# A change to a kernel

A Trainium2 kernel in Tile for eight cores. Each change is traced through the code before it is run; then its result is given, and at the end why.

## The inputs

From the reference program:

~~~python
kernel_name = 'mk_adj_resnorm_d2_adj_r2_614c04'
~~~

The reference program's inputs, by name, type and shape, before any split over the cores:

~~~text
x: bfloat16 [8, 1024, 128]
adj: bfloat16 [1024, 1024]
L0_gnn_Theta1: bfloat16 [640, 128]
L0_gnn_bias: bfloat16 [128]
L1_gnn_W: bfloat16 [128, 128]
L1_gnn_a_src: bfloat16 [128, 1]
L1_gnn_a_dst: bfloat16 [128, 1]
~~~

## The kernel

This version passes the check below.

~~~python
import concourse.bass as bass
import concourse.tile as tile
from concourse import mybir
from concourse.masks import make_identity
F32 = mybir.dt.float32
BF = mybir.dt.bfloat16
ALU = mybir.AluOpType
ACT = mybir.ActivationFunctionType
ENG = mybir.EngineType
P = 128
T = 8
N = 1024
PARTS = [(0, 3), (3, 6), (6, 8)]
ACT_S = [(5, 7), (1, 3, 5, 7), (1, 3, 5, 7)]
def input_shard_spec():
    return {"x": (("core_a", "core_b", "hbm"), None, None)}
def kernel(tc, ins, outs):
    nc = tc.nc
    x, adj = ins["x"], ins["adj"]
    theta, bias = ins["L0_gnn_Theta1"], ins["L0_gnn_bias"]
    W, a_src, a_dst = ins["L1_gnn_W"], ins["L1_gnn_a_src"], ins["L1_gnn_a_dst"]
    out = outs[0]
    mm = nc.tensor.matmul
    with (
        tc.tile_pool(name="c", bufs=1) as c,
        tc.tile_pool(name="w", bufs=3) as wk,
        tc.tile_pool(name="pt", bufs=2, space=bass.MemoryType.PSUM) as pt,
        tc.tile_pool(name="pm", bufs=5, space=bass.MemoryType.PSUM) as pm,
        tc.tile_pool(name="pd", bufs=1, space=bass.MemoryType.PSUM) as pd,
        tc.manual_schedule(engines={ENG.PE, ENG.DVE, ENG.Activation}),
    ):
        xn = c.tile([P, T, P], BF, name="xn")
        nc.sync.dma_start(out=xn[:], in_=x[0].rearrange("(p t) f -> p t f", t=T))
        th = c.tile([P, 5, P], BF, name="th")
        nc.sync.dma_start(out=th[:], in_=theta[:, :].rearrange("(k f) o -> f k o", f=P))
        A = [c.tile([P, N], BF, name=f"A{t}") for t in range(T)]
        adjv = adj[:, :].rearrange("(p t) w -> p t w", t=T)
        for t in range(T):
            nc.sync.dma_start(out=A[t][:], in_=adjv[:, t, :])
        Wt = c.tile([P, P], BF, name="Wt")
        nc.scalar.dma_start(out=Wt[:], in_=W[:, :])
        av = c.tile([P, 2], BF, name="av")
        nc.scalar.dma_start(out=av[:, 0:1], in_=a_src[:, :])
        nc.scalar.dma_start(out=av[:, 1:2], in_=a_dst[:, :])
        nc.scalar.preload_act_table_set("natural_log_exp_and_others")
        warm = c.tile([P, 512], BF, name="warm")
        nc.vector.memset(warm[:], 0.0)
        brow = c.tile([P, 4, P], BF, name="brow")
        nc.vector.memset(brow[:], 0.0)
        onr = c.tile([P, P], BF, name="onr")
        nc.vector.memset(onr[:], 0.0)
        nc.vector.memset(onr[0:1, :], 1.0)
        eps = c.tile([P, 1], F32, name="eps")
        nc.vector.memset(eps[:], 1e-5)
        ident = c.tile([P, P], BF, name="ident")
        make_identity(nc, ident[:])
        nid = c.tile([P, P], BF, name="nid")
        nc.gpsimd.tensor_scalar(nid[:], ident[:], -1.0, None, ALU.mult)
        cm = c.tile([P, P], BF, name="cm")
        nc.gpsimd.tensor_scalar(cm[:], ident[:], -1.0 / P, None, ALU.add)
        nc.gpsimd.dma_start(out=brow[0:1, :, :], in_=bias[:].unsqueeze(0).unsqueeze(0).to_broadcast([1, 4, P]))
        wps = pd.tile([P, 512], F32, name="wps", tag="d")
        def keep_warm(n):
            for _ in range(n):
                mm(wps[:], lhsT=warm[:, 0:P], rhs=warm[:], start=True, stop=True)
        keep_warm(5)
        t24 = c.tile([P, P], F32, name="t24")
        thA = c.tile([P, P], BF, name="thA")
        thB = c.tile([P, P], BF, name="thB")
        thC = c.tile([P, P], BF, name="thC")
        nc.gpsimd.tensor_add(thB[:], th[:, 1, :], th[:, 3, :])
        xT = c.tile([P, T, P], BF, name="xT")
        u = c.tile([P, T, P], BF, name="u")
        y = c.tile([P, T, P], BF, name="y")
        u_ps = [pt.tile([P, 4, P], F32, name=f"u_ps{h}", tag="t") for h in range(2)]
        mk = [c.tile([P, N], BF, name=f"mk{t}") for t in range(T)]
        mT = c.tile([P, T, T, P], BF, name="mT")
        def strided(tl, t):
            return tl[:].rearrange("p (q s) -> p q s", s=T)[:, :, t]
        def mask_tile(t):
            nc.vector.tensor_scalar(mk[t][:], A[t][:], 0.0, None, ALU.is_gt)
            nc.vector.tensor_tensor(strided(mk[t], t), strided(A[t], t), nid[:], ALU.is_gt)
        def mask_transpose(t):
            m_ps = pt.tile([P, T, P], BF, name="m_ps", tag="t")
            for s in range(T):
                nc.tensor.transpose(m_ps[:, s, :], strided(mk[t], s), ident[:])
            if t in (5, 7):
                nc.vector.tensor_copy(mT[:, :, t, :], m_ps[:])
            else:
                nc.scalar.copy(mT[:, :, t, :], m_ps[:])
        def strided_mm(h, s_, ps, rhs):
            for k in range(4):
                mm(ps[h][:, k, :], lhsT=strided(A[s_], h * 4 + k), rhs=rhs[:, s_, :], start=False, stop=(s_ == T - 1), skip_group_check=True)
        for h in range(2):
            hs = slice(h * 4, h * 4 + 4)
            xT_ps = pm.tile([P, 4, P], BF, name="xT_ps", tag="m")
            for k in range(4):
                nc.tensor.transpose(xT_ps[:, k, :], xn[:, h * 4 + k, :], ident[:])
            if h == 0:
                nc.scalar.copy(xT[:, hs, :], xT_ps[:])
            else:
                nc.vector.tensor_copy(xT[:, hs, :], xT_ps[:])
        nc.vector.tensor_add(t24[:], th[:, 2, :], th[:, 4, :])
        nc.vector.tensor_scalar(thC[:], t24[:], 2.0, None, ALU.mult)
        nc.gpsimd.tensor_sub(thA[:], th[:, 0, :], t24[:])
        y_ps = [pm.tile([P, 4, P], F32, name=f"y_ps{h}", tag="m") for h in range(2)]
        z_ps = [pm.tile([P, 4, P], F32, name=f"z_ps{h}", tag="m") for h in range(2)]
        Wx = c.tile([P, P], BF, name="Wx")
        wT = c.tile([P, P], BF, name="wT")
        wa = c.tile([P, 2], BF, name="wa")
        wp = pm.tile([P, 2, P], F32, name="wp", tag="m")
        keep_warm(1)
        mm(wp[:, 0, :], lhsT=cm[:], rhs=Wt[:], start=True, stop=True)
        mm(wp[:, 1, :], lhsT=Wt[:], rhs=cm[:], start=True, stop=True)
        keep_warm(1)
        for h in range(2):
            hs = slice(h * 4, h * 4 + 4)
            for k in range(4):
                mm(u_ps[h][:, k, :], lhsT=xT[:, h * 4 + k, :], rhs=thC[:], start=(k == 0), stop=True, skip_group_check=True)
            if h == 0:
                nc.scalar.copy(u[:, hs, :], u_ps[h][:])
            else:
                nc.vector.tensor_copy(u[:, hs, :], u_ps[h][:])
        for k in range(T):
            mm(y_ps[k // 4][:, k % 4, :], lhsT=xT[:, k, :], rhs=thB[:], start=(k % 4 == 0), stop=False, skip_group_check=True)
        nc.scalar.copy(wT[:], wp[:, 1, :])
        nc.scalar.copy(Wx[:], wp[:, 0, :])
        for h in range(2):
            mm(z_ps[h][:], lhsT=onr[:], rhs=brow[:], start=True, stop=False, skip_group_check=True)
        def hop1(s_):
            strided_mm(0, s_, y_ps, u)
            strided_mm(1, s_, y_ps, u)
        def zinit(h):
            for k in range(4):
                mm(z_ps[h][:, k, :], lhsT=xT[:, h * 4 + k, :], rhs=thA[:], start=False, stop=False, skip_group_check=True)
        for s in range(T):
            hop1(s)
            mask_tile(s)
            if s == 1:
                zinit(0)
                zinit(1)
            if s == 2:
                wa_ps = pt.tile([P, 2], F32, name="wa_ps", tag="t")
                mm(wa_ps[:], lhsT=wT[:], rhs=av[:], start=True, stop=True)
                nc.vector.tensor_copy(wa[:], wa_ps[:])
            if 3 <= s < 7:
                mask_transpose(s - 3)
        nc.scalar.copy(y[:, 0:4, :], y_ps[0][:])
        nc.vector.tensor_copy(y[:, 4:8, :], y_ps[1][:])
        mask_transpose(4)
        r = c.tile([P, T, P], BF, name="r")
        rT = c.tile([P, T, P], BF, name="rT")
        xp = c.tile([P, T, P], BF, name="xp")
        R = c.tile([P, T, P], BF, name="R")
        dR = c.tile([P, T, P], BF, name="dR")
        hv = c.tile([P, T, P + 1], BF, name="hv")
        chv = c.tile([P, T, P + 1], BF, name="chv")
        q = c.tile([P, T], F32, name="q")
        v = c.tile([P, T], F32, name="v")
        vr = c.tile([P, T], F32, name="vr")
        cq = c.tile([P, T], F32, name="cq")
        nb = c.tile([P, T], F32, name="nb")
        rs = c.tile([P, T], F32, name="rs")
        Rc = c.tile([P, T], BF, name="Rc")
        Rf = c.tile([P, T], F32, name="Rf")
        ee = c.tile([P, T, 2], F32, name="ee")
        def hop2(h, s0, s1):
            for s in range(s0, s1):
                for k in range(4):
                    mm(z_ps[h][:, k, :], lhsT=strided(A[s], h * 4 + k), rhs=y[:, s, :], start=False, stop=(s == T - 1), skip_group_check=True)
        def stats(src, nt, rs_ap):
            st = wk.tile([P, nt, 6], F32, name="st", tag="st")
            mv = wk.tile([P, nt, 2], F32, name="mv", tag="mv")
            for k in range(nt):
                nc.vector.bn_stats(st[:, k, :], src(k))
            for k in range(nt):
                nc.vector.bn_aggr(mv[:, k, :], st[:, k, :])
            nc.scalar.activation(rs_ap, mv[:, :, 1], ACT.Ln, bias=eps[:])
            nc.scalar.activation(rs_ap, rs_ap, ACT.Exp, scale=-0.5)
            return mv
        def ln1_r(h):
            hs = slice(h * 4, h * 4 + 4)
            nc.vector.scalar_tensor_tensor(r[:, hs, :], z_ps[h][:], 0.0, xn[:, hs, :], ALU.max, ALU.add)
        def ln1_a(h):
            hs = slice(h * 4, h * 4 + 4)
            tp = pt.tile([P, 4, P], BF, name="tp", tag="t")
            for k in range(4):
                nc.tensor.transpose(tp[:, k, :], r[:, h * 4 + k, :], ident[:])
            nc.scalar.copy(rT[:, hs, :], tp[:])
            stats(lambda k: r[:, h * 4 + k, :], 4, rs[:, hs])
        e_ps, h_ps = {}, {}
        def ln1_e(h):
            e_ps[h] = pt.tile([P, 4, 2], F32, name="e_ps", tag="t")
            for k in range(4):
                mm(e_ps[h][:, k, :], lhsT=rT[:, h * 4 + k, :], rhs=wa[:], start=True, stop=True)
            h_ps[h] = pm.tile([P, 4, P], F32, name="h_ps", tag="m")
            for k in range(4):
                mm(h_ps[h][:, k, :], lhsT=rT[:, h * 4 + k, :], rhs=Wx[:], start=True, stop=True)
        def ln1_ee(h):
            hs = slice(h * 4, h * 4 + 4)
            nc.vector.tensor_tensor(ee[:, hs, :], e_ps[h][:], rs[:, hs].unsqueeze(2).to_broadcast([P, 4, 2]), ALU.mult)
            nc.scalar.activation(Rc[:, hs], ee[:, hs, 0], ACT.Exp, scale=0.8)
            nc.scalar.activation(v[:, hs], ee[:, hs, 1], ACT.Exp)
            nc.scalar.activation(q[:, hs], ee[:, hs, 1], ACT.Exp, scale=-0.8)
        def ln1_R(h):
            hs = slice(h * 4, h * 4 + 4)
            R_ps = pm.tile([P, 4, P], F32, name="R_ps", tag="m")
            for k in range(4):
                mm(R_ps[:, k, :], lhsT=Rc[:, h * 4 + k:h * 4 + k + 1].to_broadcast([P, P]), rhs=ident[:], start=True, stop=True)
            nc.scalar.copy(R[:, hs, :], R_ps[:])
            nc.scalar.copy(hv[:, hs, 0:P], h_ps[h][:])
        def ln1_small(h):
            hs = slice(h * 4, h * 4 + 4)
            nc.vector.tensor_tensor(vr[:, hs], v[:, hs], rs[:, hs], ALU.mult)
            with nc.allow_low_precision(reason="bf16 matmul operand"):
                nc.vector.reciprocal(hv[:, hs, P:P + 1], rs[:, hs].unsqueeze(2))
            nc.vector.tensor_tensor(cq[:, hs], q[:, hs], vr[:, hs], ALU.mult)
            nc.vector.tensor_scalar(nb[:, hs], cq[:, hs], -1.0, None, ALU.mult)
            for k in (1, 3):
                t = h * 4 + k
                nc.gpsimd.tensor_scalar(chv[:, t, :], hv[:, t, :], cq[:, t:t + 1], None, ALU.mult)
        def ln1_d(h):
            hs = slice(h * 4, h * 4 + 4)
            nc.vector.tensor_copy(Rf[:, hs], Rc[:, hs])
            for k in range(4):
                t = h * 4 + k
                nc.vector.tensor_scalar(dR[:, t, :], ident[:], Rf[:, t:t + 1], None, ALU.mult)
        def ln1_x(h):
            for k in range(4):
                t = h * 4 + k
                nc.gpsimd.tensor_scalar(xp[:, t, :], r[:, t, :], rs[:, t:t + 1], None, ALU.mult)
        hop2(0, 0, 4)
        hop2(1, 0, 4)
        hop2(0, 4, 8)
        ln1_r(0)
        hop2(1, 4, 7)
        ln1_a(0)
        hop2(1, 7, 8)
        ln1_r(1)
        mask_transpose(5)
        keep_warm(1)
        ln1_e(0)
        ln1_ee(0)
        ln1_a(1)
        keep_warm(1)
        mask_transpose(6)
        ln1_R(0)
        ln1_small(0)
        keep_warm(1)
        ln1_e(1)
        mask_transpose(7)
        ln1_ee(1)
        keep_warm(2)
        ln1_d(0)
        ln1_R(1)
        ln1_small(1)
        ln1_x(0)
        ln1_d(1)
        ln1_x(1)
        ats = {}
        def attend(part, i0, i1, act):
            nt = i1 - i0
            at = pm.tile([P, 3, P + 1], F32, name="at_ps", tag="m")
            ats[part] = at
            dve = [s for s in range(T) if s not in act]
            cps, prs = {}, {}
            def cmm(s):
                cps[s] = pt.tile([P, nt, P], F32, name="cp", tag="t")
                for k in range(nt):
                    mm(cps[s][:, k, :], lhsT=strided(mk[i0 + k], s), rhs=dR[:, i0 + k, :], start=True, stop=True)
            def dmax(s):
                prs[s] = wk.tile([P, nt, P], BF, name="pr", tag="pr")
                nc.vector.tensor_scalar(prs[s][:], R[:, i0:i1, :], q[:, s:s + 1], vr[:, s:s + 1], ALU.max, ALU.mult)
            def attn(lt, rhs, first=False, last=False):
                for k in range(nt):
                    mm(at[:, k, :], lhsT=lt(k), rhs=rhs, start=(first and k == 0), stop=last, skip_group_check=True)
            order = []
            di, ai = list(dve), list(act)
            for j in range(T):
                if di and (len(ai) == 0 or len(di) >= len(ai)):
                    order.append(di.pop(0))
                else:
                    order.append(ai.pop(0))
            for s in act[:2]:
                cmm(s)
            for s in dve[:2]:
                dmax(s)
            nd = na = 2
            for j, s in enumerate(order):
                last = j == T - 1
                pp = wk.tile([P, nt, P], BF, name="pp", tag=("pa" if s in act else "pp"))
                if s in act:
                    nc.scalar.activation(pp[:], cps[s][:], ACT.Relu, scale=vr[:, s:s + 1], bias=nb[:, s:s + 1])
                    attn(lambda k: mT[:, s, i0 + k, :], chv[:, s, :], first=(j == 0))
                    attn(lambda k: pp[:, k, :], hv[:, s, :], last=last)
                    if na < len(act):
                        cmm(act[na])
                        na += 1
                else:
                    nc.vector.tensor_tensor(pp[:], prs[s][:], mT[:, s, i0:i1, :], ALU.mult)
                    if nd < len(dve):
                        dmax(dve[nd])
                        nd += 1
                    attn(lambda k: pp[:, k, :], hv[:, s, :], first=(j == 0), last=last)
        def epilogue(part, i0, i1):
            nt = i1 - i0
            at = ats[part]
            rd = wk.tile([P, nt], F32, name="rd", tag="rd")
            nc.vector.reciprocal(rd[:], at[:, 0:nt, P])
            g = wk.tile([P, nt, P], BF, name="g", tag="g")
            E = wk.tile([P, nt, P], BF, name="E", tag="E")
            G = wk.tile([P, nt, P], BF, name="G", tag="G")
            nc.vector.tensor_tensor(g[:], at[:, 0:nt, 0:P], rd[:].unsqueeze(2).to_broadcast([P, nt, P]), ALU.mult)
            nc.scalar.activation(E[:], g[:], ACT.Exp)
            nc.vector.tensor_scalar(G[:], g[:], 0.0, None, ALU.max)
            nc.vector.tensor_scalar(E[:], E[:], 1.0, None, ALU.min)
            na = (nt + 1) // 2
            r2 = [pm.tile([P, n, P], F32, name="r2", tag="m") for n in (na, nt - na)]
            for b, (k0, k1) in enumerate(((0, na), (na, nt))):
                mm(r2[b][:], lhsT=ident[:], rhs=xp[:, i0 + k0:i0 + k1, :], start=True, stop=False)
                mm(r2[b][:], lhsT=ident[:], rhs=G[:, k0:k1, :], start=False, stop=False)
            for b, (k0, k1) in enumerate(((0, na), (na, nt))):
                mm(r2[b][:], lhsT=ident[:], rhs=E[:, k0:k1, :], start=False, stop=True)
            src = lambda k: r2[0][:, k, :] if k < na else r2[1][:, k - na, :]
            rs2 = wk.tile([P, nt], F32, name="rs2", tag="rs2")
            nm2 = wk.tile([P, nt], F32, name="nm2", tag="nm2")
            mv = stats(src, nt, rs2[:])
            nc.vector.scalar_tensor_tensor(nm2[:], mv[:, :, 0], -1.0, rs2[:], ALU.mult, ALU.mult)
            ot = c.tile([P, nt, P], BF, name=f"ot{part}")
            for k in range(nt):
                if k < na:
                    nc.scalar.activation(ot[:, k, :], src(k), ACT.Identity, scale=rs2[:, k:k + 1], bias=nm2[:, k:k + 1])
                else:
                    nc.vector.tensor_scalar(ot[:, k, :], src(k), rs2[:, k:k + 1], nm2[:, k:k + 1], ALU.mult, ALU.add)
            every = c.tile([P, 8, nt, P], BF, name=f"every{part}")
            with tc.collective(replica_groups=[list(range(8))], shared_outs=[every[:]], sems=1) as cc:
                (recv,) = cc.sems
                inc = cc.remote_dma_broadcast_einops(every[:], ot[:], remote_sem=recv, repeat="R p t f -> S p R t f")
                cc.wait_inc(recv, inc, acquire=[every[:]])
            ov = out[:, :, :].rearrange("b (p t) f -> p b t f", t=T)
            for b in range(2):
                nc.sync.dma_start(out=ov[:, 4 * b:4 * b + 4, i0:i1, :], in_=every[:, 4 * b:4 * b + 4, :, :])
        for part, (i0, i1) in enumerate(PARTS):
            attend(part, i0, i1, ACT_S[part])
            if part > 0:
                epilogue(part - 1, *PARTS[part - 1])
        epilogue(len(PARTS) - 1, *PARTS[-1])
~~~

## The check

Each version is built for the chip and then run in the instruction-level simulator with its race detector on. The run must end, and the outputs must be finite and agree with the reference within bounds. A version can fail by a data race, a semaphore race, a deadlock, NaN or inf, wrong values, a read of memory that it has not written, or a refusal by the build. The simulator fills memory that was never written with NaN and refuses most reads of bytes that still belong to an earlier tile. Tile gives a tile its slot at its first write; tiles of one tag take their slots in the order in which the code first writes them, while other ready work may be reordered; a deadlock over slots is found when the kernel is built.

## Change 1, to the kernel above

~~~diff
--- before.py
+++ after.py
@@ -11,7 +11,8 @@
 T = 8
 N = 1024
 PARTS = [(0, 3), (3, 6), (6, 8)]
-ACT_S = [(5, 7), (1, 3, 5, 7), (1, 3, 5, 7)]
+ACT_S = [(3, 5, 7), (1, 3, 5, 6, 7), (1, 3, 5, 7)]
+CQ = (1, 3, 5, 6, 7)
 def input_shard_spec():
     return {"x": (("core_a", "core_b", "hbm"), None, None)}
 def kernel(tc, ins, outs):
@@ -59,8 +60,8 @@
         cm = c.tile([P, P], BF, name="cm")
         nc.gpsimd.tensor_scalar(cm[:], ident[:], -1.0 / P, None, ALU.add)
         nc.gpsimd.dma_start(out=brow[0:1, :, :], in_=bias[:].unsqueeze(0).unsqueeze(0).to_broadcast([1, 4, P]))
-        wps = pd.tile([P, 512], F32, name="wps", tag="d")
         def keep_warm(n):
+            wps = pd.tile([P, 512], F32, name="wps", tag="d")
             for _ in range(n):
                 mm(wps[:], lhsT=warm[:, 0:P], rhs=warm[:], start=True, stop=True)
         keep_warm(5)
@@ -77,15 +78,18 @@
         mT = c.tile([P, T, T, P], BF, name="mT")
         def strided(tl, t):
             return tl[:].rearrange("p (q s) -> p q s", s=T)[:, :, t]
-        def mask_tile(t):
+        def mask_gt(t):
             nc.vector.tensor_scalar(mk[t][:], A[t][:], 0.0, None, ALU.is_gt)
+        def mask_diag(t):
             nc.vector.tensor_tensor(strided(mk[t], t), strided(A[t], t), nid[:], ALU.is_gt)
-        def mask_transpose(t):
-            m_ps = pt.tile([P, T, P], BF, name="m_ps", tag="t")
+        def mask_transpose(t, eng):
+            m_ps = (pt.tile([P, T, P], BF, name="m_ps", tag="t") if t < 3 else pd.tile([P, T, P], BF, name="m_psd", tag="d"))
             for s in range(T):
                 nc.tensor.transpose(m_ps[:, s, :], strided(mk[t], s), ident[:])
-            if t in (5, 7):
+            if eng == "v":
                 nc.vector.tensor_copy(mT[:, :, t, :], m_ps[:])
+            elif eng == "p":
+                nc.gpsimd.tensor_copy(mT[:, :, t, :], m_ps[:])
             else:
                 nc.scalar.copy(mT[:, :, t, :], m_ps[:])
         def strided_mm(h, s_, ps, rhs):
@@ -135,19 +139,22 @@
                 mm(z_ps[h][:, k, :], lhsT=xT[:, h * 4 + k, :], rhs=thA[:], start=False, stop=False, skip_group_check=True)
         for s in range(T):
             hop1(s)
-            mask_tile(s)
-            if s == 1:
+            mask_gt(s)
+            if s:
+                mask_diag(s - 1)
+            if s == 0:
                 zinit(0)
+            if s == 2:
                 zinit(1)
-            if s == 2:
+            if s == 4:
                 wa_ps = pt.tile([P, 2], F32, name="wa_ps", tag="t")
                 mm(wa_ps[:], lhsT=wT[:], rhs=av[:], start=True, stop=True)
                 nc.vector.tensor_copy(wa[:], wa_ps[:])
-            if 3 <= s < 7:
-                mask_transpose(s - 3)
         nc.scalar.copy(y[:, 0:4, :], y_ps[0][:])
         nc.vector.tensor_copy(y[:, 4:8, :], y_ps[1][:])
-        mask_transpose(4)
+        mask_diag(T - 1)
+        mask_transpose(0, "s")
+        mask_transpose(1, "v")
         r = c.tile([P, T, P], BF, name="r")
         rT = c.tile([P, T, P], BF, name="rT")
         xp = c.tile([P, T, P], BF, name="xp")
@@ -181,13 +188,17 @@
         def ln1_r(h):
             hs = slice(h * 4, h * 4 + 4)
             nc.vector.scalar_tensor_tensor(r[:, hs, :], z_ps[h][:], 0.0, xn[:, hs, :], ALU.max, ALU.add)
-        def ln1_a(h):
+        def ln1_t(h):
             hs = slice(h * 4, h * 4 + 4)
             tp = pt.tile([P, 4, P], BF, name="tp", tag="t")
             for k in range(4):
                 nc.tensor.transpose(tp[:, k, :], r[:, h * 4 + k, :], ident[:])
             nc.scalar.copy(rT[:, hs, :], tp[:])
-            stats(lambda k: r[:, h * 4 + k, :], 4, rs[:, hs])
+        def ln1_s(h):
+            stats(lambda k: r[:, h * 4 + k, :], 4, rs[:, h * 4:h * 4 + 4])
+        def ln1_a(h):
+            ln1_t(h)
+            ln1_s(h)
         e_ps, h_ps = {}, {}
         def ln1_e(h):
             e_ps[h] = pt.tile([P, 4, 2], F32, name="e_ps", tag="t")
@@ -214,20 +225,16 @@
             nc.vector.tensor_tensor(vr[:, hs], v[:, hs], rs[:, hs], ALU.mult)
             with nc.allow_low_precision(reason="bf16 matmul operand"):
                 nc.vector.reciprocal(hv[:, hs, P:P + 1], rs[:, hs].unsqueeze(2))
+            nc.vector.tensor_copy(Rf[:, hs], Rc[:, hs])
             nc.vector.tensor_tensor(cq[:, hs], q[:, hs], vr[:, hs], ALU.mult)
-            nc.vector.tensor_scalar(nb[:, hs], cq[:, hs], -1.0, None, ALU.mult)
-            for k in (1, 3):
-                t = h * 4 + k
+            nc.gpsimd.tensor_scalar(nb[:, hs], cq[:, hs], -1.0, None, ALU.mult)
+        def ln1_c(ts):
+            for t in ts:
                 nc.gpsimd.tensor_scalar(chv[:, t, :], hv[:, t, :], cq[:, t:t + 1], None, ALU.mult)
-        def ln1_d(h):
-            hs = slice(h * 4, h * 4 + 4)
-            nc.vector.tensor_copy(Rf[:, hs], Rc[:, hs])
-            for k in range(4):
-                t = h * 4 + k
-                nc.vector.tensor_scalar(dR[:, t, :], ident[:], Rf[:, t:t + 1], None, ALU.mult)
-        def ln1_x(h):
-            for k in range(4):
-                t = h * 4 + k
+        def ln1_d(t):
+            nc.vector.tensor_scalar(dR[:, t, :], ident[:], Rf[:, t:t + 1], None, ALU.mult)
+        def ln1_x(ts):
+            for t in ts:
                 nc.gpsimd.tensor_scalar(xp[:, t, :], r[:, t, :], rs[:, t:t + 1], None, ALU.mult)
         hop2(0, 0, 4)
         hop2(1, 0, 4)
@@ -237,28 +244,17 @@
         ln1_a(0)
         hop2(1, 7, 8)
         ln1_r(1)
-        mask_transpose(5)
-        keep_warm(1)
         ln1_e(0)
+        ln1_t(1)
         ln1_ee(0)
-        ln1_a(1)
-        keep_warm(1)
-        mask_transpose(6)
+        ln1_s(1)
+        mask_transpose(2, "v")
         ln1_R(0)
         ln1_small(0)
-        keep_warm(1)
         ln1_e(1)
-        mask_transpose(7)
-        ln1_ee(1)
         keep_warm(2)
-        ln1_d(0)
-        ln1_R(1)
-        ln1_small(1)
-        ln1_x(0)
-        ln1_d(1)
-        ln1_x(1)
         ats = {}
-        def attend(part, i0, i1, act):
+        def attend(part, i0, i1, act, hooks):
             nt = i1 - i0
             at = pm.tile([P, 3, P + 1], F32, name="at_ps", tag="m")
             ats[part] = at
@@ -276,20 +272,30 @@
                     mm(at[:, k, :], lhsT=lt(k), rhs=rhs, start=(first and k == 0), stop=last, skip_group_check=True)
             order = []
             di, ai = list(dve), list(act)
-            for j in range(T):
-                if di and (len(ai) == 0 or len(di) >= len(ai)):
-                    order.append(di.pop(0))
-                else:
-                    order.append(ai.pop(0))
-            for s in act[:2]:
-                cmm(s)
+            if part == 0:
+                order = sorted(dve) + sorted(act)
+            else:
+                for j in range(T):
+                    if di and (len(ai) == 0 or len(di) >= len(ai)):
+                        order.append(di.pop(0))
+                    else:
+                        order.append(ai.pop(0))
+            nd = na = 0
+            if part > 0:
+                for s in act[:2]:
+                    cmm(s)
+                na = 2
             for s in dve[:2]:
                 dmax(s)
-            nd = na = 2
+            nd = 2
             for j, s in enumerate(order):
                 last = j == T - 1
                 pp = wk.tile([P, nt, P], BF, name="pp", tag=("pa" if s in act else "pp"))
                 if s in act:
+                    if na == 0:
+                        for s_ in act[:2]:
+                            cmm(s_)
+                        na = 2
                     nc.scalar.activation(pp[:], cps[s][:], ACT.Relu, scale=vr[:, s:s + 1], bias=nb[:, s:s + 1])
                     attn(lambda k: mT[:, s, i0 + k, :], chv[:, s, :], first=(j == 0))
                     attn(lambda k: pp[:, k, :], hv[:, s, :], last=last)
@@ -302,46 +308,70 @@
                         dmax(dve[nd])
                         nd += 1
                     attn(lambda k: pp[:, k, :], hv[:, s, :], first=(j == 0), last=last)
+                for f in hooks.get(j, ()):
+                    f()
         def epilogue(part, i0, i1):
             nt = i1 - i0
-            at = ats[part]
-            rd = wk.tile([P, nt], F32, name="rd", tag="rd")
-            nc.vector.reciprocal(rd[:], at[:, 0:nt, P])
-            g = wk.tile([P, nt, P], BF, name="g", tag="g")
-            E = wk.tile([P, nt, P], BF, name="E", tag="E")
-            G = wk.tile([P, nt, P], BF, name="G", tag="G")
-            nc.vector.tensor_tensor(g[:], at[:, 0:nt, 0:P], rd[:].unsqueeze(2).to_broadcast([P, nt, P]), ALU.mult)
-            nc.scalar.activation(E[:], g[:], ACT.Exp)
-            nc.vector.tensor_scalar(G[:], g[:], 0.0, None, ALU.max)
-            nc.vector.tensor_scalar(E[:], E[:], 1.0, None, ALU.min)
             na = (nt + 1) // 2
-            r2 = [pm.tile([P, n, P], F32, name="r2", tag="m") for n in (na, nt - na)]
-            for b, (k0, k1) in enumerate(((0, na), (na, nt))):
-                mm(r2[b][:], lhsT=ident[:], rhs=xp[:, i0 + k0:i0 + k1, :], start=True, stop=False)
-                mm(r2[b][:], lhsT=ident[:], rhs=G[:, k0:k1, :], start=False, stop=False)
-            for b, (k0, k1) in enumerate(((0, na), (na, nt))):
-                mm(r2[b][:], lhsT=ident[:], rhs=E[:, k0:k1, :], start=False, stop=True)
-            src = lambda k: r2[0][:, k, :] if k < na else r2[1][:, k - na, :]
-            rs2 = wk.tile([P, nt], F32, name="rs2", tag="rs2")
-            nm2 = wk.tile([P, nt], F32, name="nm2", tag="nm2")
-            mv = stats(src, nt, rs2[:])
-            nc.vector.scalar_tensor_tensor(nm2[:], mv[:, :, 0], -1.0, rs2[:], ALU.mult, ALU.mult)
-            ot = c.tile([P, nt, P], BF, name=f"ot{part}")
-            for k in range(nt):
-                if k < na:
-                    nc.scalar.activation(ot[:, k, :], src(k), ACT.Identity, scale=rs2[:, k:k + 1], bias=nm2[:, k:k + 1])
-                else:
-                    nc.vector.tensor_scalar(ot[:, k, :], src(k), rs2[:, k:k + 1], nm2[:, k:k + 1], ALU.mult, ALU.add)
-            every = c.tile([P, 8, nt, P], BF, name=f"every{part}")
-            with tc.collective(replica_groups=[list(range(8))], shared_outs=[every[:]], sems=1) as cc:
-                (recv,) = cc.sems
-                inc = cc.remote_dma_broadcast_einops(every[:], ot[:], remote_sem=recv, repeat="R p t f -> S p R t f")
-                cc.wait_inc(recv, inc, acquire=[every[:]])
-            ov = out[:, :, :].rearrange("b (p t) f -> p b t f", t=T)
-            for b in range(2):
-                nc.sync.dma_start(out=ov[:, 4 * b:4 * b + 4, i0:i1, :], in_=every[:, 4 * b:4 * b + 4, :, :])
-        for part, (i0, i1) in enumerate(PARTS):
-            attend(part, i0, i1, ACT_S[part])
-            if part > 0:
-                epilogue(part - 1, *PARTS[part - 1])
-        epilogue(len(PARTS) - 1, *PARTS[-1])
+            d = {}
+            def s0():
+                at = ats[part]
+                rd = wk.tile([P, nt], F32, name="rd", tag="rd")
+                nc.vector.reciprocal(rd[:], at[:, 0:nt, P])
+                g = wk.tile([P, nt, P], BF, name="g", tag="g")
+                nc.vector.tensor_tensor(g[:], at[:, 0:nt, 0:P], rd[:].unsqueeze(2).to_broadcast([P, nt, P]), ALU.mult)
+                E = wk.tile([P, nt, P], BF, name="E", tag="E")
+                nc.scalar.activation(E[:], g[:], ACT.Exp)
+                G = wk.tile([P, nt, P], BF, name="G", tag="G")
+                nc.vector.tensor_scalar(G[:], g[:], 0.0, None, ALU.max)
+                d.update(E=E, G=G)
+            def s1():
+                E, G = d["E"], d["G"]
+                nc.vector.tensor_scalar(E[:], E[:], 1.0, None, ALU.min)
+                r2 = [pm.tile([P, n, P], F32, name="r2", tag="m") for n in (na, nt - na)]
+                for b, (k0, k1) in enumerate(((0, na), (na, nt))):
+                    mm(r2[b][:], lhsT=ident[:], rhs=xp[:, i0 + k0:i0 + k1, :], start=True, stop=False)
+                    mm(r2[b][:], lhsT=ident[:], rhs=G[:, k0:k1, :], start=False, stop=False)
+                for b, (k0, k1) in enumerate(((0, na), (na, nt))):
+                    mm(r2[b][:], lhsT=ident[:], rhs=E[:, k0:k1, :], start=False, stop=True)
+                d["src"] = lambda k: r2[0][:, k, :] if k < na else r2[1][:, k - na, :]
+            def s2():
+                d["rs2"] = wk.tile([P, nt], F32, name="rs2", tag="rs2")
+                d["mv"] = stats(d["src"], nt, d["rs2"][:])
+            def s3():
+                rs2, src = d["rs2"], d["src"]
+                nm2 = wk.tile([P, nt], F32, name="nm2", tag="nm2")
+                nc.vector.scalar_tensor_tensor(nm2[:], d["mv"][:, :, 0], -1.0, rs2[:], ALU.mult, ALU.mult)
+                ot = c.tile([P, nt, P], BF, name=f"ot{part}")
+                for k in range(nt):
+                    if k < na:
+                        nc.scalar.activation(ot[:, k, :], src(k), ACT.Identity, scale=rs2[:, k:k + 1], bias=nm2[:, k:k + 1])
+                    else:
+                        nc.vector.tensor_scalar(ot[:, k, :], src(k), rs2[:, k:k + 1], nm2[:, k:k + 1], ALU.mult, ALU.add)
+                every = c.tile([P, 8, nt, P], BF, name=f"every{part}")
+                with tc.collective(replica_groups=[list(range(8))], shared_outs=[every[:]], sems=1) as cc:
+                    (recv,) = cc.sems
+                    inc = cc.remote_dma_broadcast_einops(every[:], ot[:], remote_sem=recv, repeat="R p t f -> S p R t f")
+                    cc.wait_inc(recv, inc, acquire=[every[:]])
+                ov = out[:, :, :].rearrange("b (p t) f -> p b t f", t=T)
+                for b in range(2):
+                    nc.sync.dma_start(out=ov[:, 4 * b:4 * b + 4, i0:i1, :], in_=every[:, 4 * b:4 * b + 4, :, :])
+            return s0, s1, s2, s3
+        hooks0 = {
+            0: [lambda: ln1_ee(1)],
+            1: [lambda: ln1_small(1), lambda: ln1_R(1), lambda: ln1_c((1, 3)), lambda: ln1_c((5, 6, 7)), lambda: mask_transpose(4, "s"), lambda: [ln1_d(t) for t in (0, 1, 2)]],
+            2: [lambda: ln1_x((0, 1, 2)), lambda: mask_transpose(3, "s")],
+            3: [lambda: [ln1_d(t) for t in (3, 4, 5)]],
+            5: [lambda: mask_transpose(5, "v")],
+            7: [lambda: ln1_x((3, 4, 5)), lambda: ln1_x((6, 7))],
+        }
+        attend(0, *PARTS[0], ACT_S[0], hooks0)
+        e0 = epilogue(0, *PARTS[0])
+        e0[0]()
+        hooks1 = {1: [e0[1]], 2: [lambda: mask_transpose(6, "s")], 3: [e0[2]], 4: [lambda: [ln1_d(t) for t in (6, 7)], lambda: mask_transpose(7, "s")], 5: [e0[3]]}
+        attend(1, *PARTS[1], ACT_S[1], hooks1)
+        e1 = epilogue(1, *PARTS[1])
+        e1[0]()
+        attend(2, *PARTS[2], ACT_S[2], {1: [e1[1]], 3: [e1[2]], 5: [e1[3]]})
+        for f in epilogue(2, *PARTS[2]):
+            f()
~~~

### Trace

1. Hunks, in the diff's order.
 - `ACT_S` becomes `(3, 5, 7), (1, 3, 5, 6, 7), (1, 3, 5, 7)`. `CQ` is new and is never read.
 - `wps` moves inside `keep_warm`: one tile per call, tag "d", `pd` with `bufs=1`.
 - `mask_tile` splits into `mask_gt` and `mask_diag`. `mask_transpose(t, eng)` uses `pt` for t < 3 and `pd` tag "d" otherwise, and has a GpSimd branch.
 - The hop loop moves `zinit`, `wa_ps` and the diagonal writes. Transposes 0 and 1 now follow the y copies.
 - `ln1_a` splits into `ln1_t` and `ln1_s`. `ln1_small` gains the `Rf` copy and puts `nb` on GpSimd. `ln1_c`, `ln1_d` and `ln1_x` take tile lists.
 - The code before `attend` no longer calls `ln1_ee(1)`, `ln1_R(1)`, `ln1_small(1)`, `ln1_d` or `ln1_x`.
 - `attend` takes hooks, orders part 0 as `sorted(dve) + sorted(act)`, and delays `cmm` there.
 - `epilogue` becomes four closures called from hooks.

2. Tag "d". Does one bank with alternating `wps` and `m_psd` deadlock? Each `wps` has only TensorE writes. Each `m_psd` has eight transposes and one copy traced right after them. First writes run `keep_warm(5)`, `keep_warm(1)` twice, `keep_warm(2)`, then masks 4, 3, 5, 6, 7. No tile stays held while a later one is needed to free it. `m_psd` is 8 x 128 x 2 = 2048 bytes, one bank. Closed.

3. GpSimd reading PSUM would be illegal: the Trainium skill's PSUM page says GpSimd cannot touch PSUM. Does any call pass "p"? The calls are (0,"s"), (1,"v"), (2,"v"), (4,"s"), (3,"s"), (5,"v"), (6,"s"), (7,"s"). The branch is never traced. The moved `nb` operation reads `cq` and writes `nb`, both in SBUF. Closed.

4. Masks. `mask_diag(s - 1)` for s = 1..7 covers tiles 0..6, and `mask_diag(T - 1)` covers 7. All come before `mask_transpose(0, "s")`. Part 0 reads `mT[:, s, 0:3, :]`, whose tiles 0, 1, 2 are transposed before `attend(0, ...)`. Part 1 needs tiles 3, 4, 5: hooks 2, 1 and 5 of part 0. Part 2 needs 6 and 7: hooks 2 and 4 of part 1. Each producer precedes its readers.

5. Tag "t", two slots. First writes run u_ps0, u_ps1, wa_ps, m_ps0, m_ps1, tp0, e_ps0, tp1, m_ps2, e_ps1, then cp tiles.
 - m_ps2 needs the slot of e_ps0, which `ln1_ee(0)` frees on VectorE. That instruction is traced before `ln1_s(1)` and the m_ps2 copy, so VectorE reaches it first.
 - The first cp needs m_ps2's slot, and the second needs e_ps1's slot, freed in hook 0 of part 0, well before `cmm` at j = 5.
 No cycle.

6. Tag "m", five slots. After z_ps is consumed, the live tiles are at most h_ps0, R_ps0, h_ps1, at0 and R_ps1, and h_ps0 and R_ps0 are copied in `ln1_R(0)` before `attend`. In part 1, at0 is read out by `e0[0]()`, leaving at1 and two r2 tiles. Fits.

7. Part 0 by hand. `act = (3, 5, 7)`, so `dve = [0, 1, 2, 4, 6]` and `order = [0, 1, 2, 4, 6, 3, 5, 7]`.
 - Before the loop, `dmax(0)` and `dmax(1)` read `q` and `vr` columns 0 and 1, written by `ln1_ee(0)` and `ln1_small(0)`. `nd = 2`.
 - j = 0, s = 0: the product, then `dmax(dve[2])` = `dmax(2)`, `nd = 3`, then `attn`. The hooks run last: `ln1_ee(1)` writes `Rc`, `v` and `q` columns 4:8.
 - j = 1, s = 1: the product, then `dmax(dve[3])` = `dmax(4)`, `nd = 4`, then `attn`, and only then `for f in hooks.get(j, ()): f()`, whose first entry is `ln1_small(1)`.

8. Does `dmax(4)` have its operands? It reads `q[:, 4:5]`, written in hook 0, and `vr[:, 4:5]` in `tensor_scalar(prs[s][:], R[:, i0:i1, :], q[:, s:s + 1], vr[:, s:s + 1], ALU.max, ALU.mult)`. The sole writer of `vr` is `nc.vector.tensor_tensor(vr[:, hs], v[:, hs], rs[:, hs], ALU.mult)` in `ln1_small`. `ln1_small(0)` writes columns 0:4. Columns 4:8 come from `ln1_small(1)`, whose only call is now in `hooks0[1]`, after the j = 1 body.

9. Could the scheduler place the write first? Both instructions are on VectorE, which is in the `manual_schedule` set. The dependency traced from program order is write-after-read, with the read first. Moving the write ahead would break it. So `dmax(4)` reads column 4 of `vr` before anything has written it. `vr` is a `c` tile with its own name and `bufs=1`, so no earlier write of that column exists. The old code called `ln1_small(1)` before `attend`, and that call was removed from there.

10. Consequence: if the read is let through, the multiply takes the unwritten bytes, NaN in the simulator, into all of `prs[4]`. At j = 3 the product with `mT` feeds `attn`, and `at` of part 0 would become NaN. At j = 2, `dmax(6)` comes after `ln1_small(1)`, so source 6 is fine. Only source 4 is hit, but its value reaches every target tile of part 0.

11. Remaining operands. `chv` for sources 3, 5, 7 and 1, 6 is written in hook 1 after `ln1_R(1)` and `ln1_small(1)`. `dR` 0..2 is written in hook 1, before `cmm(3)` at j = 5; `dR` 3..5 in hook 3; `dR` 6, 7 in part 1's hook 4. `xp` tiles precede their r2 matmuls. `Rf` is copied after `Rc`. Part 1's order is 1, 3, 0, 5, 2, 6, 4, 7 and finds its columns written. No second missing producer appears.

12. Weighing: slots, banks and engines close. One fault remains and does not depend on timing: `vr[:, 4:5]` is read one hook too early. The first event is a read of never-written memory, and NaN in the attention result would follow from it. The forecast is therefore an unwritten read, with a NaN report as the nearest alternative label.

Verdict before the run: it reads memory that it has not written, or goes out of bounds (chance of passing: 4 in 100).

### Result

The version read memory that it had not written, or went out of bounds.

~~~text
concourse.bass_interp.WorkerFailure: Worker process crashed during simulation: 1 (exit code 1), 2 (exit code 1), 3 (exit code 1), 4 (exit code 1), 5 (exit code 1), 6 (exit code 1), 7 (exit code 1), 8 (exit code 1)
Worker 1 raised RuntimeError: Attempt to read data for sbuf tensor vr_354 (id: 53) accessed memory that's uninitialized
(The other workers' errors are in this exception's `raised`, and on stderr.)
~~~

## Trying a fix

Steps 8 and 9 found this fault: the uninitialized tensor `vr_354` in worker 1's message is `vr`, whose column 4 `dmax(4)` reads in the j = 1 body before `ln1_small(1)` runs in `hooks0[1]`. The repair moves that call into `hooks0[0]`, after `ln1_ee(1)`.

~~~diff
--- before.py
+++ after.py
@@ -359,6 +359,6 @@
             return s0, s1, s2, s3
         hooks0 = {
-            0: [lambda: ln1_ee(1)],
-            1: [lambda: ln1_small(1), lambda: ln1_R(1), lambda: ln1_c((1, 3)), lambda: ln1_c((5, 6, 7)), lambda: mask_transpose(4, "s"), lambda: [ln1_d(t) for t in (0, 1, 2)]],
+            0: [lambda: ln1_ee(1), lambda: ln1_small(1)],
+            1: [lambda: ln1_R(1), lambda: ln1_c((1, 3)), lambda: ln1_c((5, 6, 7)), lambda: mask_transpose(4, "s"), lambda: [ln1_d(t) for t in (0, 1, 2)]],
             2: [lambda: ln1_x((0, 1, 2)), lambda: mask_transpose(3, "s")],
             3: [lambda: [ln1_d(t) for t in (3, 4, 5)]],
~~~

After hook 0, `v`, `q`, `rs` and `Rc` columns 4:8 are all written, so `ln1_small(1)` has its operands and `vr` column 4 precedes `dmax(4)`. `ln1_small` allocates no tile, so slot order and space are unchanged. `ln1_c` still follows both writers of `hv` in hook 1. The remaining risk is a later fault that the stopped run never reached, such as a race or wrong values; the recounted producers of parts 1 and 2 all come before their readers. Chance of passing: 88 in 100.

The patched version passed the check.

The run confirms that, with `ln1_small(1)` in `hooks0[0]`, the whole check passes; the patched version was not run on a chip. The patch cures the fault and keeps the new `ACT_S` and the hooks. It gives up one trip of delay: VectorE now meets that work, which waits for the exponentials of `ln1_ee(1)`, before trip 1's product. Calling `ln1_ee(1)` and `ln1_small(1)` before `attend`, as the first kernel did, would also put the write ahead of the read (not run).

## Why change 1 failed

The rule that decides the case is that Tile orders accesses as the code writes them: a read traced before the write that it needs gets old bytes, and the later write becomes write-after-read and cannot help. The printed code gives the order, and the message reports the unwritten read of `vr`. The first passing kernel was protected because it called `ln1_small(1)` before `attend`. A chip would multiply by whatever the column held, so part 0's attention would be wrong there too (not run).

The trace in hindsight. Steps 7 and 8 decided it: the trip-by-trip run of `dmax` against the place where hooks execute. The message confirms the tensor but gives no column. The patched version, which only moves `ln1_small(1)` to the end of the trip before `dmax(4)`, supports column 4. Two details of step 1 are false. `ln1_d` takes a single tile index, as `def ln1_d(t):` shows, and only `ln1_c` and `ln1_x` take lists. Not all four closures of `epilogue` are called from hooks: `e0[0]()` and `e1[0]()` are called directly, and so are all four of part 2. The verdict rests on neither. The open doubt left in step 12, whether the unwritten read or a NaN is reported first, is settled for the read. Step 11 found no second missing producer, and the passing run agrees; the patched version keeps the slot and PSUM layout closed in steps 2, 5 and 6.

To carry over. When a producer is moved into a hook that runs at the end of a loop trip, list the indices that the loop's body and its prefetch read up to and including that trip, and check that each operand column has been written before its read. Changing a split such as `ACT_S` alters that list.
